# A change to a kernel

A Trainium2 kernel in raw Bass. Each change is traced through the code before it is run; then its result is given, and at the end why.

## The inputs

From the reference program:

~~~python
kernel_name = 'mk_vit_tower_d2_tok_img256_r4_98cb6f'
~~~

The reference program's inputs, by name, type and shape:

~~~text
x: float32 [64, 1, 128, 128]
L0_tok_W: float32 [7, 64]
L0_tok_b: float32 [64]
L0_attn_Wq: float32 [64, 64]
L0_attn_Wk: float32 [64, 64]
L0_attn_Wv: float32 [64, 64]
L0_attn_Wo: float32 [64, 64]
L0_ffn_ln1_w: float32 [64]
L0_ffn_ln2_w: float32 [64]
L0_ffn_wq: float32 [64, 64]
L0_ffn_wk: float32 [32, 64]
L0_ffn_wv: float32 [32, 64]
L0_ffn_wo: float32 [64, 64]
L0_ffn_router_w: float32 [8, 64]
L0_ffn_w1: float32 [8, 170, 64]
L0_ffn_w2: float32 [8, 64, 170]
L0_ffn_w3: float32 [8, 170, 64]
L1_attn_Wq: float32 [64, 256]
L1_attn_Wkv: float32 [64, 512]
L1_attn_Wout: float32 [256, 64]
L1_attn_bout: float32 [64]
L1_attn_Wg: float32 [64, 256]
L1_attn_bg: float32 [256]
L1_attn_lq1: float32 [16]
L1_attn_lk1: float32 [16]
L1_attn_lq2: float32 [16]
L1_attn_lk2: float32 [16]
L1_attn_ln_gamma: float32 [32]
L1_attn_ln_beta: float32 [32]
L1_ffn_router_w: float32 [8, 64]
L1_ffn_w1: float32 [8, 682, 64]
L1_ffn_w2: float32 [8, 64, 682]
L1_ffn_w3: float32 [8, 682, 64]
~~~

## The kernel

This version passes the check below. Parts that the changes do not touch are left out, as marked.

~~~python
import math
import numpy as np
import concourse.bass as bass
from concourse import mybir
from contextlib import ExitStack
B = 64
IMG = 128
SIDE = 8
L = SIDE * SIDE
C = 64
P = 128
NTOK = B * L
NT = NTOK // P
GT = 4
NG = NT // GT
GTOK = GT * P
# ... lines 17 to 19 left out
NE = 8
HID0, HID1 = 170, 682
NH0, HD = 4, 16
NH1 = 8
DV = 32
LAMBDA_INIT = 0.8 - 0.6 * math.exp(-0.3)
# ... lines 26 to 31 stand in the diff
        scale = n / SIDE
        centre = (np.arange(SIDE) + 0.5) * scale - 0.5
        w = np.maximum(0, 1 - np.abs(centre[None, :] - np.arange(n)[:, None]) / scale)
        return (w / w.sum(0, keepdims=True)).T
# ... lines 36 to 44 left out
    parts = {}
    def add(name, a):
        full = np.zeros((P, a.shape[1]), np.float32)
        full[:a.shape[0]] = a
        parts[name] = full
# ... lines 50 to 58 left out
    same = (p[:, None] // L == p[None, :] // L) & (p[:, None] <= p[None, :])
# ... lines 60 to 63 left out
    add("cos_sin", np.concatenate([np.tile(np.cos(angle), (NH0, 1)), np.tile(np.sin(angle), (NH0, 1))]))
# ... lines 65 to 68 left out
    add("q_sel", np.concatenate([np.eye(C), q_rot.T], 1))
    rep = np.zeros((C, C // 2))
    for h in range(NH0):
        rep[h * HD:(h + 1) * HD, (h // 2) * HD:(h // 2 + 1) * HD] = np.eye(HD)
# ... lines 73 to 78 stand in the diff
        cols[name] = (at, at + a.shape[1])
# ... lines 80 to 86 stand in the diff
            return ctx.enter_context(nc.sbuf_tensor(name, shape, dt))
        phase_sems = []
        def sem(ctx, name):
            s = ctx.enter_context(nc.semaphore(name))
            if ctx is not top:
                phase_sems.append(s)
            return s
# ... lines 94 to 101 left out
        def bc(ap, dims):
            return ap.unsqueeze(2).broadcast_to(list(ap.shape) + [dims])
        def over(ap, n):
            return ap.unsqueeze(1).broadcast_to([ap.shape[0], n, ap.shape[1]])
        PS = top.enter_context(nc.psum_tensor("PS", [P, 8, 512], F32))
        H = tile(top, "H", [P, NT, C])
        KC = tile(top, "KC", [P, sum(b - a for a, b in [cols[k] for k in cols])])
        def k(name, rows=P):
            a, b = cols[name]
            return KC[0:rows, a:b]
        ident = k("ident")
# ... lines 113 to 122 left out
        LNW = tile(top, "LNW", [C, 2])
# ... lines 124 to 129 left out
        consts_ok = sem(top, "consts_ok")
        with ExitStack() as ctx:
# ... lines 132 to 157 left out
            block = phase_block(ctx)
            @block.sync
            def _(sp):
                sp.dma_start(KC[:], d["consts"]).then_inc(consts_in, 16)
                sp.dma_start(WT[:], d["L0_tok_W"]).then_inc(consts_in, 16)
                for i in range(B // NIM):
                    sp.dma_start(IM[:, i * NIM:(i + 1) * NIM, :],
                                 d["x"][i * NIM:(i + 1) * NIM].rearrange("b r c -> r b c")).then_inc(img_in[i], 16)
                tok_rows = tok_dram.rearrange("(t p x) c -> t p (x c)", p=P, x=SIDE)
                for t in range(NG // 2):
                    sp.wait_ge(tok_ready, t + 1)
                    sp.dma_start(tok_rows[t], HT[:, t, :]).then_inc(tok_out, 16)
                sp.wait_ge(tok_out, 16 * (NG // 2))
                sp.dma_start(H[:], tok_dram.rearrange("(t p) c -> p t c", p=P)).then_inc(tok_in, 16)
                sp.wait_ge(tok_in, 16)
            @block.scalar
            def _(act):
# ... lines 175 to 191 left out
            def _(pe):
# ... lines 193 to 225 left out
            def _(dve):
                dve.wait_ge(weights_in, 16 * 18)
                nc.vector.memset(NHALF[:], -0.5).then_inc(consts_ok, 1)
                nc.vector.tensor_tensor(LP[:], LQ[:, 0::2, :], LQ[:, 1::2, :], ALU.mult).then_inc(w_step, 1)
                dve.wait_ge(w_step, 1)
                nc.vector.tensor_reduce(LS[:], LP[:], op=ALU.add, axis=AX.X).then_inc(w_step, 2)
# ... lines 232 to 238 left out
                nc.vector.tensor_reduce(VM[:], wv, op=ALU.add, axis=AX.X).then_inc(w_step, 1)
# ... lines 240 to 251 left out
                nc.vector.tensor_scalar(WV0[:], WV0R[:], LNW[:, 0:1], None, ALU.mult).then_inc(prep_done, 1)
                for t in range(NG // 2):
                    dve.wait_ge(tok_mm, t + 1)
                    nc.vector.tensor_tensor(HT[:, t, :].rearrange("p (x c) -> p x c", x=SIDE),
# ... lines 256 to 268 stand in the diff
                    tile(ctx, f"{name}_{f}", [P, STREAMS, GT]) for f in ("total", "ssq", "var", "rstd"))
                self.cen, self.sq, self.z = (tile(ctx, f"{name}_{f}", [P, STREAMS, GT, C]) for f in ("cen", "sq", "z"))
                self.total_ok, self.cen_ok, self.sq_ok, self.ssq_ok, self.var_ok, self.rstd_ok, self.z_ok = (
                    sem(ctx, f"{name}_{f}_ok") for f in ("total", "cen", "sq", "ssq", "var", "rstd", "z"))
            def centre(self, dve, s, n, src):
                nc.vector.tensor_reduce(self.total[:, s], src, op=ALU.add, axis=AX.X).then_inc(self.total_ok, 1)
                dve.wait_ge(self.total_ok, n)
                nc.vector.scalar_tensor_tensor(out=self.cen[:, s], in0=bc(self.total[:, s], C), scalar=-1.0 / C,
                                               in1=src, op0=ALU.mult, op1=ALU.add).then_inc(self.cen_ok, 1)
# ... lines 278 to 280 left out
            def variance(self, dve, s, n, eps):
                dve.wait_ge(self.sq_ok, n)
                nc.vector.tensor_reduce(self.ssq[:, s], self.sq[:, s], op=ALU.add, axis=AX.X).then_inc(self.ssq_ok, 1)
                dve.wait_ge(self.ssq_ok, n)
                nc.vector.tensor_scalar(self.var[:, s], self.ssq[:, s], 1.0 / C, eps, ALU.mult, ALU.add).then_inc(self.var_ok, 1)
# ... lines 286 to 288 left out
            def scale(self, dve, s, n):
                dve.wait_ge(self.rstd_ok, n)
                nc.vector.tensor_tensor(self.z[:, s], self.cen[:, s], bc(self.rstd[:, s], C), ALU.mult).then_inc(self.z_ok, 1)
        def tiles(a, g):
            return a[:, bass.ds(g * GT, GT), :]
        with ExitStack() as ctx:
            ln = Norm(ctx, "b_ln")
            zT = tile(ctx, "b_zT", [C, STREAMS, GTOK])
# ... lines 297 to 305 stand in the diff
                    ns = [it * STREAMS + s + 1 for s in range(STREAMS)]
                    hs = [tiles(H, it * STREAMS + s) for s in range(STREAMS)]
                    for s, n in enumerate(ns):
# ... lines 309 to 316 left out
                    for s, n in enumerate(ns):
                        dve.wait_ge(sc_mm, n)
                        nc.vector.scalar_tensor_tensor(
                            out=att[:, s], in0=PS[:, 4 * s + 3, :].rearrange("p (t l) -> p t l", l=P), scalar=0.0,
                            in1=over(k("lin_mask"), GT), op0=ALU.max, op1=ALU.mult).then_inc(att_ok, 1)
                    for s, n in enumerate(ns):
                        dve.wait_ge(ctx_mm, n)
                        nc.vector.tensor_tensor(hs[s], hs[s], PS[:, 4 * s, 0:GT * C].rearrange("p (t c) -> p t c", c=C),
                                                ALU.add).then_inc(h_ok, 1)
            @block.scalar
            def _(act):
                with act.Fori(0, NG // STREAMS) as it:
                    ns = [it * STREAMS + s + 1 for s in range(STREAMS)]
                    for s, n in enumerate(ns):
                        ln.square(act, s, n)
                    for s, n in enumerate(ns):
                        act.wait_ge(zT_mm, n)
                        nc.scalar.activation(zT[:, s], PS[0:C, 4 * s, :], ACT.Copy).then_inc(zT_ok, 1)
                    for s, n in enumerate(ns):
                        act.wait_ge(u_mm, n)
                        nc.scalar.activation(uT[:, s], PS[0:C, 4 * s + 1, :], ACT.Copy).then_inc(u_ok, 1)
            @block.gpsimd
            def _(pool):
                with pool.Fori(0, NG // STREAMS) as it:
                    for s in range(STREAMS):
                        ln.power(pool, s, it * STREAMS + s + 1)
            @block.tensor
            def _(pe):
# ... lines 345 to 371 left out
        with ExitStack() as ctx:
            ln = Norm(ctx, "c_ln")
# ... lines 374 to 383 left out
            mx = tile(ctx, "c_mx", [P, STREAMS, GT * NH0])
# ... lines 385 to 387 left out
            yT = tile(ctx, "c_yT", [C, STREAMS, GTOK])
# ... lines 389 to 393 left out
            block = phase_block(ctx)
# ... lines 395 to 397 left out
            def _(dve):
# ... lines 399 to 451 left out
            def _(act):
                with act.Fori(0, NG // STREAMS) as it:
# ... lines 454 to 459 left out
                    for s, n in enumerate(ns):
                        act.wait_ge(kr_mm, n)
                        for h in range(NH0):
                            last = nc.scalar.activation(kb[:, s, :, h, :], by_seq(PS[:, 4 * s + 3, :]), ACT.Copy,
                                                        scale=k("head_mask")[:, h:h + 1])
# ... lines 465 to 476 left out
            def _(pool):
                nc.gpsimd.memset(vb[:], 0.0).then_inc(init, 1)
                pool.wait_ge(init, 1)
                for h in range(2):
                    nc.gpsimd.memset(vb[h * L:(h + 1) * L, :, :, :, h, HD:HD + 1], 1.0).then_inc(init, 1)
                    pool.wait_ge(init, h + 2)
                with pool.Fori(0, NG // STREAMS) as it:
                    ns = [it * STREAMS + s + 1 for s in range(STREAMS)]
                    for s, n in enumerate(ns):
                        ln.power(pool, s, n)
                    for s, n in enumerate(ns):
                        pool.wait_ge(rq_ok, n)
                        nc.gpsimd.tensor_tensor(rr[:, s], rq[:, s], NHALF[:, 0:GT], ALU.pow).then_inc(rr_ok, 1)
            @block.tensor
            def _(pe):
                pe.wait_ge(init, 3)
                with pe.Fori(0, NG // STREAMS) as it:
# ... lines 494 to 510 left out
                        nc.tensor.matmul(PS[:, 4 * s + 3, :], k("fold"), k2[:, s], start=True, stop=True).then_inc(kr_mm, 1)
                    for s, n in enumerate(ns):
                        wait_apart(pe, q_ok, n)
                        pe.wait_ge(kb_ok, n)
                        for b in range(GB):
                            at = (b // 2) * NH0 * L
# ... lines 517 to 528 left out
                    for s, n in enumerate(ns):
                        pe.wait_ge(eT_ok, n)
                        pe.wait_ge(vb_ok, n)
                        for b in range(GB):
                            for m in range(2):
                                at = ((b // 2) * 2 + m) * 2 * (HD + 1)
# ... lines 535 to 543 left out
                    for s, n in enumerate(ns):
                        pe.wait_ge(yT_ok, n)
# ... lines 546 to 548 left out
                        last.then_inc(o_mm, 1)
        def features(layer):
            src = X2 if layer == 0 else H
# ... lines 552 to 559 stand in the diff
                    with dve.Fori(0, NG // STREAMS) as it:
                        ns = [it * STREAMS + s + 1 for s in range(STREAMS)]
                        gs = [it * STREAMS + s for s in range(STREAMS)]
                        for s, n in enumerate(ns):
                            if layer == 0:
                                nc.vector.tensor_copy(ln.cen[:, s], tiles(src, gs[s])).then_inc(ln.cen_ok, 1)
                            else:
                                ln.centre(dve, s, n, tiles(src, gs[s]))
                        for s, n in enumerate(ns):
# ... lines 569 to 579 stand in the diff
                @block.scalar
                def _(act):
                    with act.Fori(0, NG // STREAMS) as it:
                        ns = [it * STREAMS + s + 1 for s in range(STREAMS)]
                        for s, n in enumerate(ns):
# ... lines 585 to 594 stand in the diff
                        for s in range(STREAMS):
                            ln.power(pool, s, it * STREAMS + s + 1)
                @block.tensor
                def _(pe):
# ... lines 599 to 611 stand in the diff
                            last.then_inc(lg_mm, 1)
        def experts(layer):
# ... lines 614 to 781 stand in the diff
            ln = Norm(ctx, "e_ln")
            HP = 2 * NH1
            BLK = 2 * L
# ... lines 785 to 790 left out
            mx = tile(ctx, "e_mx", [P, 2, HP])
# ... lines 792 to 803 left out
            (init, zT_mm, zT_ok, q_mm, k_mm, g_mm, q_ok, kb_ok, tg_ok, v_mm, vb_ok, sc_mm, mx_ok, sub_ok, exp_ok, eT_mm, eT_ok,
             av_mm, rs_ok, lam_ok, o2_ok, o_ok, osq_ok, ov_ok, var_ok, or_ok, on_ok, gam_ok, bet_ok, og_ok, oT_mm, oT_ok, out_mm,
             ob_ok, h_ok) = (sem(ctx, "e_" + n) for n in names)
            block = phase_block(ctx)
# ... lines 808 to 810 left out
            def _(dve):
# ... lines 812 to 861 left out
            def _(pool):
# ... lines 863 to 913 left out
                    def turned(t):
                        act.wait_ge(eT_mm, it * GT + t + 1)
                        nc.scalar.activation(eT[:, t % 2].rearrange("p m l -> p (m l)"), PS[:, 4:6, :].rearrange("p k n -> p (k n)"),
                                             ACT.Copy).then_inc(eT_ok, 1)
# ... lines 918 to 926 left out
            def _(pe):
                pe.wait_ge(init, 4)
                with pe.Fori(0, NG) as it:
# ... lines 930 to 962 left out
                    def turn(t):
                        pe.wait_ge(exp_ok, it * GT + t + 1)
                        for m in range(NH1):
                            last = nc.tensor.transpose(PS[:, 4 + m // 4, m % 4 * P:(m % 4 + 1) * P],
                                                       sc[:, t % 2, 2 * m:2 * m + 2, :].rearrange("p h l -> p (h l)"), ident)
                        last.then_inc(eT_mm, 1)
# ... lines 969 to 1004 left out
        with ExitStack() as ctx:
            out_done = sem(ctx, "out_done")
            block = phase_block(ctx)
            @block.sync
            def _(sp):
                sp.dma_start(out.rearrange("(t p) c -> p t c", p=P), H[:]).then_inc(out_done, 16)
                sp.wait_ge(out_done, 16)
def kernel(**inputs):
    import numpy as _np
    import concourse.bacc as _bacc
    from concourse import mybir as _mybir
    from concourse.bass_utils import run_bass_kernel_spmd as _run
    a = {n: _np.asarray(v) for n, v in inputs.items()}
    consts, cols = constants()
    def rows(v):
        return _np.broadcast_to(v[None], (P,) + v.shape)
    def up_weights(w1, w3):
        ne, hid, c = w1.shape
        full = hid // P * P
        t1, t3 = w1.transpose(0, 2, 1), w3.transpose(0, 2, 1)
        last = _np.zeros((ne, c, P), w1.dtype)
        last[:, :, 0:hid - full] = t1[:, :, full:]
        last[:, :, C:C + hid - full] = t3[:, :, full:]
        one = _np.concatenate([t1[:, :, :full], t3[:, :, :full], last], 2)
        return _np.concatenate([one, one], 1)
    def down_weights(w2):
        ne, c, hid = w2.shape
        chunks = hid // P + 1
        t = _np.zeros((ne, chunks * P, c), w2.dtype)
        t[:, :hid] = w2.transpose(0, 2, 1)
        return t.reshape(ne, chunks, P, c).transpose(0, 2, 1, 3)
    host = {
        "consts": consts,
        "x": a["x"][:, 0],
        "L0_tok_W": a["L0_tok_W"],
        "L0_attn_Wq": a["L0_attn_Wq"], "L0_attn_Wk": a["L0_attn_Wk"], "L0_attn_Wv": a["L0_attn_Wv"],
        "L0_attn_WoT": a["L0_attn_Wo"].T,
        "L0_ffn_wq": a["L0_ffn_wq"], "L0_ffn_wk": a["L0_ffn_wk"],
        "L0_ffn_wvT": a["L0_ffn_wv"].T, "L0_ffn_woT": a["L0_ffn_wo"].T,
        "L1_qkv": _np.concatenate([a["L1_attn_Wq"], a["L1_attn_Wkv"]], 1),
        "L1_gate": _np.concatenate([a["L1_attn_Wg"], a["L1_attn_bg"][None]], 0),
# ... lines 1046 to 1051 stand in the diff
        "w13_0": up_weights(a["L0_ffn_w1"], a["L0_ffn_w3"]), "w2_0": down_weights(a["L0_ffn_w2"]),
        "w13_1": up_weights(a["L1_ffn_w1"], a["L1_ffn_w3"]), "w2_1": down_weights(a["L1_ffn_w2"]),
    }
# ... lines 1055 to 1064 left out
~~~

## The check

Each version is built for the chip and then run in the instruction-level simulator with its race detector on. The run must end, and the outputs must be finite and agree with the reference within bounds. A version can fail by a data race, a semaphore race, a deadlock, NaN or inf, wrong values, a read of memory that it has not written, or a refusal by the build. The simulator fills memory that was never written with NaN and refuses most reads of bytes that still belong to an earlier tile.

## Change 1, to the kernel above

~~~diff
--- before.py
+++ after.py
@@ -26,6 +26,10 @@
 LN_EPS, RMS_EPS = 1e-5, 1e-6
 WSCALE = 64.0
 STREAMS = 2
+ETOK = 256
+NET = 40
+RW_ = C + 2
+assert NET % 4 == 0 and NET * ETOK >= 2 * NTOK + (NE - 1) * ETOK
 MAPS = [(0, 0), (1, 0), (0, 1), (1, 1), (3, 2), (2, 3), (3, 3)]
 def constants():
     def resize(n):
@@ -73,6 +77,11 @@
     add("k_sel", np.concatenate([rep.T, (q_rot @ rep).T], 1))
     add("causal", np.where(p[:, None] % L >= np.arange(L)[None, :], 0.0, -1e30))
     add("head_mask", ((p[:, None] % C) // HD == np.arange(NH0)[None, :]).astype(float))
+    add("before", (p[:, None] < p[None, :]).astype(float))
+    add("ones", np.ones((P, P)))
+    add("token", p[:, None] + P * np.arange(2 * NT)[None, :])
+    add("tile_at", np.tile(ETOK * np.arange(NET, dtype=float), (P, 1)))
+    add("empty", np.concatenate([np.zeros((P, C)), 2.0 * NTOK + p[:, None], np.zeros((P, 1))], 1))
     add("first", np.tile(np.arange(NE, 0, -1.0), (P, 1)))
     cols, at = {}, 0
     for name, a in parts.items():
@@ -80,7 +89,7 @@
         at += a.shape[1]
     return np.concatenate(list(parts.values()), 1).astype(np.float32), cols
 def build(nc, d, out, cols):
-    F32, F16 = mybir.dt.float32, mybir.dt.float16
+    F32, F16, I32, U32 = mybir.dt.float32, mybir.dt.float16, mybir.dt.int32, mybir.dt.uint32
     ALU, ACT, AX = mybir.AluOpType, mybir.ActivationFunctionType, mybir.AxisListType
     with ExitStack() as top:
         def tile(ctx, name, shape, dt=F32):
@@ -256,13 +265,15 @@
                                             PS[:, t, :].rearrange("p (x c) -> p x c", x=SIDE),
                                             over(BTOK[:], SIDE), ALU.add).then_inc(tok_ready, 1)
         X2 = tile(top, "X2", [P, NT, C])
-        XS = tile(top, "XS", [P, NTOK], F16)
         LG = tile(top, "LG", [P, NT, NE])
-        GATES = tile(top, "GATES", [P, NE, NT])
-        def wait_apart(pe, what, n):
-            n = pe.snap(pe.to_reg(n))
-            pe.wait_ge(consts_ok, 1)
-            pe.wait_ge(what, n)
+        ROW = tile(top, "ROW", [P, 2, NT, RW_])
+        LNB = tile(top, "LNB", [P, 2, C])
+        XD = [nc.dram_tensor(f"rows{n}", ((NET + 1) * ETOK, RW_), F32, kind="Internal").ap() for n in range(2)]
+        YD = [nc.dram_tensor(f"outs{n}", (2 * NTOK + P, C), F32, kind="Internal").ap() for n in range(2)]
+        def wait_apart(eng, what, n):
+            n = eng.snap(eng.to_reg(n))
+            eng.wait_ge(consts_ok, 1)
+            eng.wait_ge(what, n)
         class Norm:
             def __init__(self, ctx, name):
                 self.total, self.ssq, self.var, self.rstd = (
@@ -297,9 +308,18 @@
             uT = tile(ctx, "b_uT", [C, STREAMS, GTOK])
             val = tile(ctx, "b_val", [P, STREAMS, GT, C])
             att = tile(ctx, "b_att", [P, STREAMS, GT, P])
+            filled, lnb_in = sem(ctx, "b_filled"), sem(ctx, "b_lnb_in")
             zT_mm, zT_ok, u_mm, u_ok, v_mm, v_ok, sc_mm, att_ok, ctx_mm, h_ok = (
                 sem(ctx, "b_" + n) for n in ("zT_mm", "zT_ok", "u_mm", "u_ok", "v_mm", "v_ok", "sc_mm", "att_ok", "ctx_mm", "h_ok"))
             block = phase_block(ctx)
+            @block.sync
+            def _(sp):
+                sp.dma_start(LNB[:], d["ln_rows"]).then_inc(lnb_in, 16)
+                for rows in XD:
+                    n = rows.shape[0] // P
+                    sp.dma_start(rows.rearrange("(t p) n -> p t n", p=P), over(k("empty"), n)).then_inc(filled, 16)
+                sp.wait_ge(lnb_in, 16)
+                sp.wait_ge(filled, 16 * len(XD))
             @block.vector
             def _(dve):
                 with dve.Fori(0, NG // STREAMS) as it:
@@ -552,8 +572,10 @@
             with ExitStack() as ctx:
                 nm = f"f{layer}"
                 ln = Norm(ctx, nm + "_ln")
+                zw = tile(ctx, nm + "_zw", [P, STREAMS, GT, C])
                 fT = tile(ctx, nm + "_fT", [C, STREAMS, GTOK])
-                fT_mm, fT_ok, hi_ok, lo_ok, lg_mm, lg_ok = (sem(ctx, f"{nm}_{n}") for n in ("fT_mm", "fT_ok", "hi_ok", "lo_ok", "lg_mm", "lg_ok"))
+                zw_ok, row_ok, fT_mm, fT_ok, lg_mm, lg_ok = (
+                    sem(ctx, f"{nm}_{n}") for n in ("zw_ok", "row_ok", "fT_mm", "fT_ok", "lg_mm", "lg_ok"))
                 block = phase_block(ctx)
                 @block.vector
                 def _(dve):
@@ -569,11 +591,8 @@
                             ln.variance(dve, s, n, RMS_EPS if layer == 0 else LN_EPS)
                         for s, n in enumerate(ns):
                             ln.scale(dve, s, n)
-                        for s, n in enumerate(ns):
-                            dve.wait_ge(fT_ok, n)
-                            dve.wait_ge(hi_ok, n)
-                            at = bass.ds(gs[s] * GTOK, GTOK)
-                            nc.vector.tensor_tensor(XS[C:P, at], fT[:, s], XS[0:C, at], ALU.subtract).then_inc(lo_ok, 1)
+                            dve.wait_ge(ln.z_ok, n)
+                            nc.vector.tensor_tensor(zw[:, s], ln.z[:, s], over(LNB[:, layer, :], GT), ALU.mult).then_inc(zw_ok, 1)
                         for s, n in enumerate(ns):
                             dve.wait_ge(lg_mm, n)
                             nc.vector.tensor_copy(tiles(LG, gs[s]), PS[:, 4 * s + 1, 0:GT * NE].rearrange("p (t e) -> p t e", e=NE)).then_inc(lg_ok, 1)
@@ -585,10 +604,10 @@
                             ln.square(act, s, n)
                         for s, n in enumerate(ns):
                             act.wait_ge(fT_mm, n)
-                            scale = LNW[:, 1:2] if layer == 0 else 1.0
-                            nc.scalar.activation(fT[:, s], PS[0:C, 4 * s, :], ACT.Copy, scale=scale).then_inc(fT_ok, 1)
-                            nc.scalar.activation(XS[0:C, bass.ds((it * STREAMS + s) * GTOK, GTOK)], PS[0:C, 4 * s, :], ACT.Copy,
-                                                 scale=scale).then_inc(hi_ok, 1)
+                            nc.scalar.activation(fT[:, s], PS[0:C, 4 * s, :], ACT.Copy).then_inc(fT_ok, 1)
+                            for c in range(2):
+                                last = nc.scalar.activation(ROW[:, c, bass.ds((it * STREAMS + s) * GT, GT), 0:C], zw[:, s], ACT.Copy)
+                            last.then_inc(row_ok, 1)
                 @block.gpsimd
                 def _(pool):
                     with pool.Fori(0, NG // STREAMS) as it:
@@ -599,13 +618,12 @@
                     with pe.Fori(0, NG // STREAMS) as it:
                         ns = [it * STREAMS + s + 1 for s in range(STREAMS)]
                         for s, n in enumerate(ns):
-                            wait_apart(pe, ln.z_ok, n)
+                            wait_apart(pe, zw_ok, n)
                             for t in range(GT):
-                                last = nc.tensor.transpose(PS[0:C, 4 * s, t * P:(t + 1) * P], ln.z[:, s, t, :], ident)
+                                last = nc.tensor.transpose(PS[0:C, 4 * s, t * P:(t + 1) * P], zw[:, s, t, :], ident)
                             last.then_inc(fT_mm, 1)
                         for s, n in enumerate(ns):
                             pe.wait_ge(fT_ok, n)
-                            pe.wait_ge(hi_ok, n)
                             for t in range(GT):
                                 last = nc.tensor.matmul(PS[:, 4 * s + 1, t * NE:(t + 1) * NE], fT[:, s, t * P:(t + 1) * P],
                                                         RW[:, layer, :], start=True, stop=True)
@@ -614,168 +632,248 @@
             hid = HID0 if layer == 0 else HID1
             full, rest = hid // P, hid % P
             wcols = (2 * full + 1) * P
-            if layer == 0:
-                body = [(s, j, (3 * s + 2 * j, 3 * s + 1)) for s in range(STREAMS) for j in range(full + 1)]
-            else:
-                body = [(s, j, (2 * (j % 3), 2 * (j % 3) + 1)) for s in range(STREAMS) for j in range(full + 1)]
-            NU, LAG, HB = len(body), 2, 3
-            YB, TB = 6, 7
+            units = [(j, j + 1) for j in range(0, full - 1, 2)] + [(full - 1, full)]
+            U, LAG, UN = len(units), 2, 4
+            PAIRS = 3
+            YB = 6
+            rows_dram, out_dram = XD[layer], YD[layer]
             with ExitStack() as ctx:
                 nm = f"x{layer}"
                 stage = tile(ctx, nm + "_stage", [P, 2, wcols])
-                whi = tile(ctx, nm + "_whi", [P, 2, wcols], F16)
-                wlo = tile(ctx, nm + "_wlo", [P, 2, wcols], F16)
-                w2 = tile(ctx, nm + "_w2", [P, 2, full + 1, C])
-                sil = tile(ctx, nm + "_sil", [P, HB, GTOK])
-                hid_t = tile(ctx, nm + "_hid", [P, HB, GTOK])
-                yT = tile(ctx, nm + "_yT", [P, 2, GTOK])
-                gy = tile(ctx, nm + "_gy", [P, 2, GT, C])
-                rt = {n: tile(ctx, f"{nm}_{n}", [P, NT, NE]) for n in ("e", "p", "w", "one1", "p2", "one2")}
-                rv = {n: tile(ctx, f"{nm}_{n}", [P, NT]) for n in ("mx", "sum", "m1", "m2", "wm", "den")}
-                whi_ok, wlo_ok, up_mm, sil_ok, hid_ok, y_mm, yT_ok, yt_mm, gy_ok, h_ok, r_step, r_exp, scaled = (
-                    sem(ctx, f"{nm}_{n}") for n in ("whi_ok", "wlo_ok", "up_mm", "sil_ok", "hid_ok", "y_mm", "yT_ok", "yt_mm",
-                                                     "gy_ok", "h_ok", "r_step", "r_exp", "scaled"))
-                w_in, w2_in = ([sem(ctx, f"{nm}_{n}{i}") for i in range(2)] for n in ("w_in", "w2_in"))
+                whi = tile(ctx, nm + "_whi", [P, NE * wcols], F16)
+                wlo = tile(ctx, nm + "_wlo", [P, NE * wcols], F16)
+                w2 = tile(ctx, nm + "_w2", [P, NE * (full + 1) * C])
+                xt = tile(ctx, nm + "_xt", [P, UN, 2, RW_])
+                xs = tile(ctx, nm + "_xs", [P, UN, ETOK], F16)
+                sil = tile(ctx, nm + "_sil", [P, PAIRS, 2 * ETOK])
+                hid_t = tile(ctx, nm + "_hid", [P, PAIRS, 2 * ETOK])
+                yg = tile(ctx, nm + "_yg", [P, UN, 2, C])
+                yid = tile(ctx, nm + "_yid", [P, UN, 2], U32)
+                y12 = tile(ctx, nm + "_y12", [P, 2, NT, C])
+                rt = [tile(ctx, f"{nm}_rt{n}", [P, NT, NE]) for n in range(10)]
+                rv = [tile(ctx, f"{nm}_rv{n}", [P, NT]) for n in range(6)]
+                re = [tile(ctx, f"{nm}_re{n}", [P, NE]) for n in range(4)]
+                of_tile = tile(ctx, nm + "_of_tile", [P, NET, NE])
+                ex_f = tile(ctx, nm + "_ex_f", [P, NET])
+                ex_i = tile(ctx, nm + "_ex_i", [P, NET], I32)
+                pos = tile(ctx, nm + "_pos", [P, 2, NT], U32)
+                (whi_ok, wlo_ok, r_step, r_exp, picked, counted, routed, xT_mm, hi_ok, xs_ok, up_mm, sil_ok, hid_ok, y_mm, yg_ok,
+                 pre_in, sent, y_in, done) = (
+                    sem(ctx, f"{nm}_{n}") for n in ("whi_ok", "wlo_ok", "r_step", "r_exp", "picked", "counted", "routed", "xT_mm", "hi_ok",
+                                                     "xs_ok", "up_mm", "sil_ok", "hid_ok", "y_mm", "yg_ok", "pre_in", "sent", "y_in", "done"))
+                w_in = [sem(ctx, f"{nm}_w_in{i}") for i in range(2)]
+                w2_in = sem(ctx, nm + "_w2_in")
+                x_in = [sem(ctx, f"{nm}_x_in{i}") for i in range(UN)]
+                y_out = [sem(ctx, f"{nm}_y_out{i}") for i in range(UN)]
                 block = phase_block(ctx)
-                GP = NG // STREAMS
+                seq = [(a, u) for a in range(UN) for u in range(U)]
+                def turned(a):
+                    return PS[0:C, 2 * ((a * U - 1) % PAIRS) + 1, ETOK:2 * ETOK]
                 @block.sync
                 def _(sp):
                     w13, w2d = d[f"w13_{layer}"], d[f"w2_{layer}"]
+                    sp.dma_start(w2[:].rearrange("p (e n) -> p e n", e=NE), w2d.rearrange("e p j c -> p e (j c)")).then_inc(w2_in, 16)
                     for e in range(NE):
                         if e >= 2:
                             sp.wait_ge(wlo_ok, e - 1)
                         sp.dma_start(stage[:, e % 2, :], w13[e]).then_inc(w_in[e % 2], 16)
-                        if e >= 2:
-                            sp.wait_ge(gy_ok, NG * (e - 1))
-                        sp.dma_start(w2[:, e % 2], w2d[e]).then_inc(w2_in[e % 2], 16)
+                    sp.wait_ge(sent, 16 * 2 * NT)
+                    with sp.Fori(0, NET // UN) as it:
+                        for a in range(UN):
+                            if a == 0:
+                                sp.wait_ge(done, it + 1)
+                            sp.dma_start(xt[:, a], rows_dram[bass.ds((it * UN + a) * ETOK, ETOK), :].rearrange("(b p) n -> p b n", p=P))\
+                              .then_inc(x_in[a], 16)
+                    for a in range(UN):
+                        sp.wait_ge(y_out[a], 32 * (NET // UN))
+                    sp.dma_start(y12[:].rearrange("p k t c -> p (k t) c"), out_dram[0:2 * NTOK, :].rearrange("(t p) c -> p t c", p=P))\
+                      .then_inc(y_in, 16)
                 @block.gpsimd
                 def _(pool):
-                    for e in range(NE):
-                        pool.wait_ge(whi_ok, e + 1)
-                        nc.gpsimd.tensor_scalar(stage[:, e % 2], stage[:, e % 2], WSCALE, None, ALU.mult).then_inc(scaled, 1)
-                        pool.wait_ge(scaled, e + 1)
-                        nc.gpsimd.tensor_tensor(wlo[:, e % 2], stage[:, e % 2], whi[:, e % 2], ALU.subtract).then_inc(wlo_ok, 1)
+                    pool.wait_ge(routed, 1)
+                    for c in range(2):
+                        for t in range(NT):
+                            nc.gpsimd.indirect_dma_start(
+                                out=rows_dram, out_offset=bass.IndirectOffsetOnAxis(ap=pos[:, c, t:t + 1], axis=0),
+                                in_=ROW[:, c, t, :], in_offset=None).then_inc(sent, 16)
+                    pool.wait_ge(sent, 16 * 2 * NT)
+                    with pool.Fori(0, NET // UN) as it:
+                        for a in range(UN):
+                            wait_apart(pool, yg_ok, it * UN + a + 1)
+                            for b in range(2):
+                                nc.gpsimd.indirect_dma_start(
+                                    out=out_dram, out_offset=bass.IndirectOffsetOnAxis(ap=yid[:, a, b:b + 1], axis=0),
+                                    in_=yg[:, a, b, :], in_offset=None).then_inc(y_out[a], 16)
+                    for a in range(UN):
+                        pool.wait_ge(y_out[a], 32 * (NET // UN))
                 @block.scalar
                 def _(act):
                     act.wait_ge(r_step, 2)
-                    nc.scalar.activation(rt["e"][:], rt["e"][:], ACT.Exp).then_inc(r_exp, 1)
-                    act.wait_ge(w_in[0], 16)
-                    nc.scalar.activation(whi[:, 0], stage[:, 0], ACT.Copy, scale=WSCALE).then_inc(whi_ok, 1)
+                    nc.scalar.activation(rt[0][:], rt[0][:], ACT.Exp).then_inc(r_exp, 1)
                     for e in range(NE):
-                        if e + 1 < NE:
-                            act.wait_ge(w_in[(e + 1) % 2], 16 * ((e + 1) // 2 + 1))
-                            if e >= 1:
-                                act.wait_ge(gy_ok, NG * e)
-                            nc.scalar.activation(whi[:, (e + 1) % 2], stage[:, (e + 1) % 2], ACT.Copy, scale=WSCALE).then_inc(whi_ok, 1)
-                        with act.Fori(0, GP) as it:
-                            def out_copy(s):
-                                i = it * STREAMS + s + e * NG
-                                act.wait_ge(y_mm, i + 1)
-                                nc.scalar.activation(yT[:, s], PS[:, YB, :], ACT.Copy).then_inc(yT_ok, 1)
-                            for u, (s, j, banks) in enumerate(body):
-                                q = it * NU + e * GP * NU + u
-                                act.wait_ge(up_mm, q + 1)
-                                rows = P if j < full else rest
-                                nc.scalar.activation(sil[0:rows, u % HB], PS[0:rows, banks[0], :], ACT.Silu,
-                                                     scale=1.0 / WSCALE).then_inc(sil_ok, 1)
-                                if s == 1 and j == (LAG if full >= LAG else full):
-                                    out_copy(0)
-                            out_copy(1)
+                        act.wait_ge(w_in[e % 2], 16 * (e // 2 + 1))
+                        nc.scalar.activation(whi[:, e * wcols:(e + 1) * wcols], stage[:, e % 2], ACT.Copy, scale=WSCALE).then_inc(whi_ok, 1)
+                    with act.Fori(0, NET // UN) as it:
+                        def split(a):
+                            act.wait_ge(xT_mm, it * UN + a + 1)
+                            nc.scalar.activation(xs[0:C, a], turned(a), ACT.Copy).then_inc(hi_ok, 1)
+                        split(0)
+                        for q, (a, u) in enumerate(seq):
+                            if u == U - 1 and a + 1 < UN:
+                                split(a + 1)
+                            act.wait_ge(up_mm, it * len(seq) + q + 1)
+                            nc.scalar.activation(sil[:, q % PAIRS], PS[:, 2 * (q % PAIRS), :], ACT.Silu, scale=1.0 / WSCALE).then_inc(sil_ok, 1)
                 @block.tensor
                 def _(pe):
-                    for e in range(NE):
-                        pe.wait_ge(wlo_ok, e + 1)
-                        pe.wait_ge(w2_in[e % 2], 16 * (e // 2 + 1))
-                        with pe.Fori(0, GP) as it:
-                            def up(u):
-                                s, j, banks = body[u]
-                                xs = XS[:, bass.ds((it * STREAMS + s) * GTOK, GTOK)]
-                                parts = ((banks[0], j * P), (banks[1], (full + j) * P)) if j < full else ((banks[0], 2 * full * P),)
+                    pe.wait_ge(picked, 1)
+                    both = rt[5][:].rearrange("p t e -> p (t e)")
+                    nc.tensor.matmul(PS[:, 0, 0:NT * NE], k("before"), both, start=True, stop=True)
+                    nc.tensor.matmul(PS[:, 1, 0:NT * NE], k("ones"), both, start=True, stop=True).then_inc(counted, 1)
+                    pe.wait_ge(wlo_ok, NE)
+                    pe.wait_ge(w2_in, 16)
+                    pe.wait_ge(routed, 1)
+                    with pe.Fori(0, NET // UN) as it:
+                        ex = [pe.value_load(ex_i[0:1, bass.ds(it * UN + a, 1)], min_val=0, max_val=NE - 1) for a in range(UN)]
+                        def turn(a):
+                            wait_apart(pe, x_in[a], it * 16 + 16)
+                            for b in range(2):
+                                last = nc.tensor.transpose(turned(a)[:, b * P:(b + 1) * P], xt[:, a, b, 0:C], ident)
+                            last.then_inc(xT_mm, 1)
+                        def up(q):
+                            a, u = seq[q]
+                            if u == 0:
+                                wait_apart(pe, xs_ok, it * UN + a + 1)
+                            for v, j in enumerate(units[u]):
+                                parts = ((0, j), (1, full + j)) if j < full else ((0, 2 * full),)
                                 for bank, col in parts:
-                                    nc.tensor.matmul(PS[:, bank, :], whi[:, e % 2, col:col + P], xs, start=True, stop=False)
-                                    last = nc.tensor.matmul(PS[:, bank, :], wlo[:, e % 2, col:col + P], xs, start=False, stop=True)
-                                last.then_inc(up_mm, 1)
-                            def down(u):
-                                s, j, _ = body[u]
-                                q = it * NU + e * GP * NU + u
-                                i = it * STREAMS + s + e * NG
-                                wait_apart(pe, hid_ok, q + 1)
+                                    o = PS[:, 2 * (q % PAIRS) + bank, v * ETOK:(v + 1) * ETOK]
+                                    at = ex[a] * wcols + col * P
+                                    nc.tensor.matmul(o, whi[:, bass.ds(at, P)], xs[:, a], start=True, stop=False)
+                                    last = nc.tensor.matmul(o, wlo[:, bass.ds(at, P)], xs[:, a], start=False, stop=True)
+                            last.then_inc(up_mm, 1)
+                        def down(q):
+                            a, u = seq[q]
+                            pe.wait_ge(hid_ok, it * len(seq) + q + 1)
+                            if u == 0 and a > 0:
+                                pe.wait_ge(yg_ok, it * UN + a)
+                            for v, j in enumerate(units[u]):
                                 rows = P if j < full else rest
-                                half = j % 2 * C
-                                last = nc.tensor.matmul(PS[half:half + C, YB, :], w2[0:rows, e % 2, j, :], hid_t[0:rows, u % HB, :],
-                                                        start=(j < 2), stop=(j + 2 > full))
-                                if j == full:
-                                    last.then_inc(y_mm, 1)
-                            def turn(s):
-                                i = it * STREAMS + s + e * NG
-                                pe.wait_ge(yT_ok, i + 1)
-                                if s == 1:
-                                    pe.wait_ge(gy_ok, i)
-                                for t in range(GT):
-                                    last = nc.tensor.matmul(PS[:, TB, t * C:(t + 1) * C], yT[:, s, t * P:(t + 1) * P],
-                                                            k("fold")[:, 0:C], start=True, stop=True)
-                                last.then_inc(yt_mm, 1)
-                            for u in range(LAG):
-                                up(u)
-                            for u in range(NU):
-                                if u + LAG < NU:
-                                    up(u + LAG)
-                                if u == full + 1:
-                                    turn(0)
-                                down(u)
-                            turn(1)
-                            pe.wait_ge(gy_ok, it * STREAMS + e * NG + 2)
+                                for b in range(2):
+                                    last = nc.tensor.matmul(
+                                        PS[:, YB + b, 0:C], hid_t[0:rows, q % PAIRS, v * ETOK + b * P:v * ETOK + (b + 1) * P],
+                                        w2[0:rows, bass.ds(ex[a] * ((full + 1) * C) + j * C, C)], start=(j == 0), stop=(j == full))
+                            if u == U - 1:
+                                last.then_inc(y_mm, 1)
+                        turn(0)
+                        nq = len(seq)
+                        for q in range(nq + LAG):
+                            if q < nq:
+                                up(q)
+                                if seq[q][1] == U - 1 and seq[q][0] + 1 < UN:
+                                    turn(seq[q][0] + 1)
+                            if q >= LAG:
+                                down(q - LAG)
+                        pe.wait_ge(yg_ok, it * UN + UN)
                 @block.vector
                 def _(dve):
-                    lg = LG[:]
                     r_at = [0]
                     def step(ins):
                         r_at[0] += 1
                         ins.then_inc(r_step, 1)
                         dve.wait_ge(r_step, r_at[0])
-                    step(nc.vector.tensor_reduce(rv["mx"][:], lg, op=ALU.max, axis=AX.X))
-                    step(nc.vector.tensor_tensor(rt["e"][:], lg, bc(rv["mx"][:], NE), ALU.subtract))
+                    tt, red = nc.vector.tensor_tensor, nc.vector.tensor_reduce
+                    prob, prob2, w, one1, both, cum, cum2, one2, full_pos, tmp = rt[0], rt[1], rt[2], rt[3], rt[5], rt[6], rt[7], rt[4], rt[8], rt[9]
+                    mx, m1, m2, wm, den, psum = rv
+                    step(red(mx[:], LG[:], op=ALU.max, axis=AX.X))
+                    step(tt(prob[:], LG[:], bc(mx[:], NE), ALU.subtract))
                     dve.wait_ge(r_exp, 1)
-                    step(nc.vector.tensor_reduce(rv["sum"][:], rt["e"][:], op=ALU.add, axis=AX.X))
-                    step(nc.vector.reciprocal(rv["sum"][:], rv["sum"][:]))
-                    step(nc.vector.tensor_tensor(rt["p"][:], rt["e"][:], bc(rv["sum"][:], NE), ALU.mult))
-                    def pick(prob, top, one):
-                        step(nc.vector.tensor_reduce(rv[top][:], prob[:], op=ALU.max, axis=AX.X))
-                        step(nc.vector.tensor_tensor(rt["w"][:], prob[:], bc(rv[top][:], NE), ALU.is_equal))
-                        step(nc.vector.tensor_tensor(rt["w"][:], rt["w"][:], over(k("first"), NT), ALU.mult))
-                        step(nc.vector.tensor_reduce(rv["wm"][:], rt["w"][:], op=ALU.max, axis=AX.X))
-                        step(nc.vector.tensor_tensor(rt[one][:], rt["w"][:], bc(rv["wm"][:], NE), ALU.is_equal))
-                    pick(rt["p"], "m1", "one1")
-                    step(nc.vector.scalar_tensor_tensor(out=rt["p2"][:], in0=rt["one1"][:], scalar=-2.0, in1=rt["p"][:], op0=ALU.mult, op1=ALU.add))
-                    pick(rt["p2"], "m2", "one2")
-                    step(nc.vector.tensor_tensor(rt["one1"][:], rt["one1"][:], rt["one2"][:], ALU.add))
-                    step(nc.vector.tensor_tensor(rt["p"][:], rt["p"][:], rt["one1"][:], ALU.mult))
-                    step(nc.vector.scalar_tensor_tensor(out=rv["den"][:], in0=rv["m1"][:], scalar=1e-9, in1=rv["m2"][:], op0=ALU.add, op1=ALU.add))
-                    step(nc.vector.reciprocal(rv["den"][:], rv["den"][:]))
-                    step(nc.vector.tensor_scalar(rv["den"][:], rv["den"][:], 1.0 / WSCALE, None, ALU.mult))
-                    step(nc.vector.tensor_tensor(GATES[:].rearrange("p e t -> p t e"), rt["p"][:], bc(rv["den"][:], NE), ALU.mult))
+                    step(red(psum[:], prob[:], op=ALU.add, axis=AX.X))
+                    step(nc.vector.reciprocal(psum[:], psum[:]))
+                    step(tt(prob[:], prob[:], bc(psum[:], NE), ALU.mult))
+                    def pick(src, top, one):
+                        step(red(top[:], src[:], op=ALU.max, axis=AX.X))
+                        step(tt(w[:], src[:], bc(top[:], NE), ALU.is_equal))
+                        step(tt(w[:], w[:], over(k("first"), NT), ALU.mult))
+                        step(red(wm[:], w[:], op=ALU.max, axis=AX.X))
+                        step(tt(one[:], w[:], bc(wm[:], NE), ALU.is_equal))
+                    pick(prob, m1, one1)
+                    step(nc.vector.scalar_tensor_tensor(out=prob2[:], in0=one1[:], scalar=-2.0, in1=prob[:], op0=ALU.mult, op1=ALU.add))
+                    pick(prob2, m2, one2)
+                    tt(both[:], one1[:], one2[:], ALU.add).then_inc(picked, 1)
+                    step(nc.vector.scalar_tensor_tensor(out=den[:], in0=m1[:], scalar=1e-9, in1=m2[:], op0=ALU.add, op1=ALU.add))
+                    step(nc.vector.reciprocal(den[:], den[:]))
+                    step(nc.vector.tensor_scalar(den[:], den[:], 1.0 / WSCALE, None, ALU.mult))
+                    step(tt(ROW[:, 0, :, C + 1], m1[:], den[:], ALU.mult))
+                    step(tt(ROW[:, 1, :, C + 1], m2[:], den[:], ALU.mult))
+                    dve.wait_ge(counted, 1)
+                    totals = PS[:, 1, 0:NT * NE].rearrange("p (t e) -> p t e", e=NE)
+                    step(nc.vector.tensor_copy(cum[:], totals))
+                    a, b, sh = cum, cum2, 1
+                    while sh < NT:
+                        nc.vector.tensor_copy(b[:, 0:sh, :], a[:, 0:sh, :])
+                        step(tt(b[:, sh:, :], a[:, sh:, :], a[:, :NT - sh, :], ALU.add))
+                        a, b, sh = b, a, 2 * sh
+                    cnt, tl, end, base = re
+                    step(nc.vector.tensor_scalar(tl[:], a[:, NT - 1, :], ETOK / 2 - 0.5, 1.0 / ETOK, ALU.add, ALU.mult))
+                    step(nc.vector.tensor_scalar(tl[:], tl[:], 8388608.0, None, ALU.add))
+                    step(nc.vector.tensor_scalar(tl[:], tl[:], -8388608.0, float(ETOK), ALU.add, ALU.mult))
+                    step(nc.vector.tensor_copy(end[:], tl[:]))
+                    for e in range(1, NE):
+                        step(tt(end[:, e:e + 1], end[:, e:e + 1], end[:, e - 1:e], ALU.add))
+                    step(tt(base[:], end[:], tl[:], ALU.subtract))
+                    step(tt(b[:], a[:], totals, ALU.subtract))
+                    step(tt(b[:], b[:], PS[:, 0, 0:NT * NE].rearrange("p (t e) -> p t e", e=NE), ALU.add))
+                    step(tt(full_pos[:], b[:], over(base[:], NT), ALU.add))
+                    for c, one in ((0, one1), (1, one2)):
+                        step(tt(tmp[:], one[:], full_pos[:], ALU.mult))
+                        step(red(wm[:], tmp[:], op=ALU.add, axis=AX.X))
+                        step(nc.vector.tensor_copy(pos[:, c, :], wm[:]))
+                        step(nc.vector.tensor_copy(ROW[:, c, :, C], k("token")[:, c * NT:(c + 1) * NT]))
+                    step(tt(of_tile[:], over(end[:], NET), bc(k("tile_at"), NE), ALU.is_le))
+                    step(red(ex_f[:], of_tile[:], op=ALU.add, axis=AX.X))
+                    step(nc.vector.tensor_scalar(ex_f[:], ex_f[:], NE - 1.0, None, ALU.min))
+                    nc.vector.tensor_copy(ex_i[:], ex_f[:]).then_inc(routed, 1)
                     for e in range(NE):
-                        with dve.Fori(0, GP) as it:
-                            def gated(s):
-                                i = it * STREAMS + s + e * NG
-                                dve.wait_ge(yt_mm, i + 1)
-                                gate = GATES[:, e, bass.ds((it * STREAMS + s) * GT, GT)]
-                                nc.vector.tensor_tensor(gy[:, s], PS[:, TB, 0:GT * C].rearrange("p (t c) -> p t c", c=C), bc(gate, C),
-                                                        ALU.mult).then_inc(gy_ok, 1)
-                                dve.wait_ge(gy_ok, i + 1)
-                                h = tiles(H, it * STREAMS + s)
-                                nc.vector.tensor_tensor(h, h, gy[:, s], ALU.add).then_inc(h_ok, 1)
-                            for u, (s, j, banks) in enumerate(body):
-                                q = it * NU + e * GP * NU + u
-                                dve.wait_ge(sil_ok, q + 1)
-                                if j < full:
-                                    nc.vector.tensor_tensor(hid_t[:, u % HB], sil[:, u % HB], PS[:, banks[1], :], ALU.mult).then_inc(hid_ok, 1)
-                                else:
-                                    nc.vector.tensor_tensor(hid_t[0:rest, u % HB], sil[0:rest, u % HB], PS[C:C + rest, banks[0], :],
-                                                            ALU.mult).then_inc(hid_ok, 1)
-                                if s == 1 and j == (LAG if full >= LAG else full):
-                                    gated(0)
-                            gated(1)
+                        dve.wait_ge(whi_ok, e + 1)
+                        nc.vector.scalar_tensor_tensor(out=wlo[:, e * wcols:(e + 1) * wcols], in0=stage[:, e % 2], scalar=WSCALE,
+                                                       in1=whi[:, e * wcols:(e + 1) * wcols], op0=ALU.mult, op1=ALU.subtract)\
+                            .then_inc(wlo_ok, 1)
+                    nc.vector.memset(ex_f[:, 0:1], 0.0).then_inc(done, 1)
+                    with dve.Fori(0, NET // UN) as it:
+                        def split(a):
+                            dve.wait_ge(hi_ok, it * UN + a + 1)
+                            nc.vector.tensor_tensor(xs[C:P, a], turned(a), xs[0:C, a], ALU.subtract).then_inc(xs_ok, 1)
+                        def gated(a):
+                            dve.wait_ge(y_mm, it * UN + a + 1)
+                            nc.vector.tensor_copy(yid[:, a], xt[:, a, :, C])
+                            last = nc.vector.tensor_tensor(yg[:, a], PS[:, YB:YB + 2, 0:C], bc(xt[:, a, :, C + 1], C), ALU.mult)
+                            last.then_inc(yg_ok, 1)
+                        split(0)
+                        for q, (a, u) in enumerate(seq):
+                            if u == U - 1 and a + 1 < UN:
+                                split(a + 1)
+                            dve.wait_ge(sil_ok, it * len(seq) + q + 1)
+                            last = None
+                            j, j2, w = *units[u], q % PAIRS
+                            if j2 < full:
+                                last = nc.vector.tensor_tensor(hid_t[:, w], sil[:, w], PS[:, 2 * w + 1, :], ALU.mult)
+                            else:
+                                nc.vector.tensor_tensor(hid_t[:, w, 0:ETOK], sil[:, w, 0:ETOK], PS[:, 2 * w + 1, 0:ETOK], ALU.mult)
+                                last = nc.vector.tensor_tensor(hid_t[0:rest, w, ETOK:], sil[0:rest, w, ETOK:],
+                                                               PS[C:C + rest, 2 * w, ETOK:], ALU.mult)
+                            last.then_inc(hid_ok, 1)
+                            if q >= LAG and seq[q - LAG][1] == U - 1:
+                                gated(seq[q - LAG][0])
+                        for a, u in seq[-LAG:]:
+                            if u == U - 1:
+                                gated(a)
+                        for a in range(UN):
+                            dve.wait_ge(y_out[a], it * 32 + 32)
+                        nc.vector.memset(ex_f[:, 0:1], 0.0).then_inc(done, 1)
+                    dve.wait_ge(y_in, 16)
+                    nc.vector.tensor_tensor(y12[:, 0], y12[:, 0], y12[:, 1], ALU.add).then_inc(r_step, 1)
+                    dve.wait_ge(r_step, r_at[0] + 1)
+                    nc.vector.tensor_tensor(H[:], H[:], y12[:, 0], ALU.add).then_inc(r_step, 1)
         features(0)
         experts(0)
         with ExitStack() as ctx:
@@ -1046,6 +1144,7 @@
         "L1_out": a["L1_attn_Wout"].reshape(2, P, C).transpose(1, 0, 2),
         "router": _np.stack([a["L0_ffn_router_w"].T, a["L1_ffn_router_w"].T], 1),
         "ln_w": _np.stack([a["L0_ffn_ln1_w"], a["L0_ffn_ln2_w"]], 1),
+        "ln_rows": rows(_np.stack([a["L0_ffn_ln2_w"], _np.ones(C, _np.float32)])),
         "tok_b": rows(a["L0_tok_b"]), "bout": rows(a["L1_attn_bout"]),
         "gamma": rows(a["L1_attn_ln_gamma"]), "beta": rows(a["L1_attn_ln_beta"]),
         "lam_q": rows(_np.stack([a["L1_attn_lq1"], a["L1_attn_lk1"], a["L1_attn_lq2"], a["L1_attn_lk2"]])),
~~~

### Trace

1. Hunks in order.
 - Constants: ETOK=256, NET=40, RW_=66.
 - KC columns: before, ones, token, tile_at, empty.
 - dtypes I32 and U32 named.
 - XS and GATES go. ROW [P,2,32,66], LNB, DRAM XD [10496,66] and YD [8320,64] arrive. `wait_apart` takes any engine.
 - Phase b: SP loads LNB and fills XD (lnb_in, filled).
 - features: zw, zw_ok, row_ok. hi_ok and lo_ok go.
 - experts: rewritten as routing, scatter, 40 tiles of 256 tokens, scatter back, one add into H. PSUM pairs 0-5, output banks 6 and 7.
 - Host: ln_rows.

2. Capacity. NTOK=4096 and NT=32. Padding each expert to 256 needs at most 8192+7*256=9984 rows, and NET*ETOK=10240. The fill uses 10496/128=82 row groups. In layer 1 wcols=1408, so whi and wlo take 22528 bytes each, stage 11264, w2 12288, y12 16384, rt 10240, sil and hid 12288, and the rest about 9 KB: roughly 116 KB. The named top tiles (H, X2, ROW, LG, LNB) add about 35 KB. That is far below 208 KiB.

3. features. Can DVE overwrite zw[:, s] while ACT still copies it to ROW, given that nothing waits on row_ok? In the next trip DVE reaches zw only after `dve.wait_ge(self.sq_ok, n)` and rstd_ok. sq_ok comes from an ACT square queued behind the ROW copies, and ScalarE is strict FIFO. PE's read of zw is covered by lg_mm. First trip: ACT waits fT_mm, which follows zw_ok. LNB was waited for by SP in phase b. `over(LNB[:, layer, :], GT)` is [P,4,64], matching z. The old ACT scale with ln2_w is now row 0 of ln_rows, and layer 1 gets ones. This holds.

4. Routing arithmetic. Matmul with "before" gives the sum over p<m inside a tile, and "ones" gives tile totals on every partition. The scan with sh=1,2,4,8,16 swaps five times and leaves a=cum2, b=cum. `tt(b[:], a[:], totals, ALU.subtract)` makes it exclusive, with one PSUM operand. Tile count: (c+127.5)/256 rounded by 2^23 gives 0 for c=0, 1 for c=1 and c=256, 2 for c=257. end is inclusive and base=end-tl. The expert of a tile is the number of ends <= 256*tile, capped at 7. Gates are m1*den and m2*den with den carrying 1/WSCALE, which undoes the scale left in the up product.

5. Routing sync. The small `tensor_copy(b[:, 0:sh, :], ...)` has no increment. Is it covered? The following step's instruction is behind it in DVE's FIFO and is waited for, so the next round reads finished bytes. `both` is written after one2's step and only PE reads it, after picked. ex_i goes to PE through `pe.wait_ge(routed, 1)`. The memset of ex_f has no wait of its own on the copy that reads it, but a chain covers it: the first wlo_ok increment is behind the copy, SP waits for it before it reloads stage for e=2, ACT waits for that load's w_in, and DVE waits for ACT's whi_ok before its e=2 wlo instruction, ahead of the memset. PE rewrites banks 0 and 1 only after routed, when DVE has read them.

6. Weights. SP reloads stage for e=2 after wlo_ok>=1. ACT waits w_in[e%2] at 16*(e//2+1), and DVE waits whi_ok e+1. For e=7, SP waits wlo_ok>=6, so stage slot 1 is free after e=5. Nothing is circular: DVE finishes routing before wlo, routing needs ACT's Exp, and Exp precedes ACT's whi work.

7. Main loop, layer 0: full=1, U=1, units [(0,1)]. turn(0) writes bank 5, columns 256-511. up(0) writes banks 0 and 1, then turn(1) writes bank 1 columns 256-511. Does DVE read bank 1 for hid while PE writes it? ACT runs `split(a + 1)` before Silu(q), and that waits xT_mm. DVE's hid waits sil_ok, so it comes after the transposes. up(2) takes banks 4 and 5 after xs_ok for tile 0. up(3) reuses banks 0 and 1, and down(0) before it waited hid_ok 1.

8. Layer 1: full=5, U=3, 12 units. turned(a) is always bank 5, whose right half the last unit (4,5) leaves free. A middle trip, q=5: up writes 4 and 5, turn(2) writes 5, split reads 5, then hid reads 4 and 5. ACT Silu reads bank 4 while DVE may read bank 5: different banks. up(6) on pair 0 follows down(3) at step 5. Last: q=12 and 13 run down(10) and down(11), and DVE's tail calls gated(3) once. Each `first_mm` clears a bank, but groups there are already complete. The Trainium skill's PSUM page says only the bits are cleared, so finished halves stay.

9. Output banks 6 and 7. down at u==0, a>0 waits yg_ok it*4+a, and the trip ends on yg_ok it*4+4. At layer 0 step 3, down(1) waits yg_ok 1, which gated(0) gives at DVE q=2. DVE q=2 first needs turn(3), issued by PE at step 2 before down(0). No cycle.

10. Operands. `xs[C:P, a]` is written at partition 64 from PSUM partition 0 and SBUF partition 0, so only one input is in SBUF. `sil[0:rest, ...]` against `PS[C:C+rest, ...]` is likewise one SBUF and one PSUM input. hid_t rows above 42 of the rest chunk are never read, because down slices `0:rows`. Dynamic weight slices end at 7*1408+1408=11264, inside the tile. Whether 34 register-addressed weight and w2 slices per tile fit PE's registers cannot be settled from printed lines.

11. DMA loop. `done` reaches 1 after wlo and SP waits it+1. x_in[a] reaches 16*(it+1). Each tile adds 32 to y_out[a], and DVE waits it*32+32 for all four before the next done. So xt, yg and yid are free before reuse. Last trip: it=9 gives 320=32*10, the value SP and Pool wait for. No wait can be met by half of a pair plus a later one.

12. Scatter destinations. The 64 ROW scatters go to distinct positions, each row once, and `sent`=1024 is waited for before any load. Real output rows c*4096+128t+p are each written once, so the y12 load finds all 8192 written. Padding rows carry 8192+p: distinct within one DMA, as repeats in one scatter would not be safe.

13. Do b=0 and b=1 of an all-padding tile both write rows 8192..8319? Tile 39 is always padding, since at most 39 tiles are used. The Trainium skill's DMA page states that DMAs on one queue are not ordered in completion, so these writes may overlap. Each writes 0 (x=0, gate=0), and `out_dram[0:2 * NTOK, :]` excludes those rows. The result cannot change, but a detector that follows indirect addresses and does not order one Pool queue could report it. It remains a place not closed by a line.

14. Weighing. Values, PSUM order, counts and space close. Riskiest is the repeated write of the dump rows: harmless to the output by the 0:2*NTOK slice, exposed only to a strict reading of indirect DRAM writes. Next is PE's register use. The riskiest PSUM access is the transpose into the spare half bank, closed by `split(a + 1)` standing before Silu. The forecast is a narrow pass, with a DRAM race on the dump rows as the leading alternative.

Verdict before the run: it passes the check (chance of passing: 56 in 100).

### Result

The version failed with a data race.

~~~text
RaceCondition: Single-core race (core 0)
WRITE(outs0) without proper synchronization with prior op WRITE(outs0) that updates x0_y_out3 to 16, but this WRITE only waited on x0_y_out3 >= 0. Both are SDMA packets (numbered per (queue, engine) ring, over the whole run, in the order their producers registered them): prior is packet #70 on SWDGE queue 0 (qPoolDynamic) engine 0; current is packet #71 on SWDGE queue 0 (qPoolDynamic) engine 0: same ring (engine 0), but no packet from #70 up to (not including) #71 carries DMB or WB, and a bit on the later packet itself orders nothing before it. Remedy: DMB or WB on the earlier packet (or one b [cut]
Prior Instruction I-1514 :  PL DMACopy out=[dt.float32@outs0_set:[[64, 8320], [1, 64]]] in=[dt.float32@x0_yg_set+384:[[512, 128], [1, 64]], dt.uint32@x0_yid_set+6:[[8, 128], [1, 1]], R[Pool_last_index_1512]] queue=qPoolDynamic mode=Copy oob_is_err=True cce_op=AluOpType.bypass single_packet=False ant_dge_precooked=False  update:S[x0_y_out3]+=16
Current Instruction I-1517 :  PL DMACopy out=[dt.float32@outs0_set:[[64, 8320], [1, 64]]] in=[dt.float32@x0_yg_set+448:[[512, 128], [1, 64]], dt.uint32@x0_yid_set+7:[[8, 128], [1, 1]], R[Pool_last_index_1515]] queue=qPoolDynamic mode=Copy oob_is_err=True cce_op=AluOpType.bypass single_packet=False ant_dge_precooked=False  update:S[x0_y_out3]+=16
~~~

## Trying a fix

Step 13 named it. Packets 70 and 71 are `sent`'s 64 plus 6 and 7: `it`=0, `a`=3, `b`=0 and 1, so any tile padded in both halves suffices, and neighbouring padded tiles too. A repair must order all scatters of one trip. The message is cut in its remedy.

~~~diff
--- before.py
+++ after.py
@@ -705,4 +705,5 @@
                                     out=out_dram, out_offset=bass.IndirectOffsetOnAxis(ap=yid[:, a, b:b + 1], axis=0),
                                     in_=yg[:, a, b, :], in_offset=None).then_inc(y_out[a], 16)
+                                wait_apart(pool, y_out[a], it * 32 + 16 * (b + 1))
                     for a in range(UN):
                         pool.wait_ge(y_out[a], 32 * (NET // UN))
~~~

Pool now waits for each scatter's full count before issuing the next: `it * 32 + 16`, then `it * 32 + 32`, so no two writes of `outs0` or `outs1` are in flight together, in one tile or across tiles. The DMAs wait on nothing later, so no cycle appears. DVE's count of 32 per trip is unchanged. Space does not grow. Eight more register waits on Pool per trip, and faults in later trips or in layer 1, remain the risks. Chance of passing: 77 in 100.

The patched version passed the check.

The run confirms that with each scatter's full count awaited the race is gone and no further fault shows; a chip run was not made. The patch cures the fault but adds more order than needed: scatters to distinct real rows now also wait for one another, so their overlap within a trip is given up. The sentence "A repair must order all scatters of one trip" was therefore too strong: only scatters that can name the same row need an order. Distinct ids for the padding rows of one trip, with `YD` enlarged, are another way to mend it. `add("empty", ...)` holds only 128 ids and the fill repeats them through `over(k("empty"), n)`, so both would have to change.

## Why change 1 failed

The deciding rule is settled: within one ring a write after an earlier write is not ordered, and the Trainium skill's DMA page gives the completion semaphore as the ordering. Before the change no DMA wrote expert outputs: DVE added each gated result into its own slice of `H`, so no dump rows existed. The change sends padding rows to rows 8192 + p of `YD`, and Pool issues `b` = 1 of a tile without waiting for `b` = 0, so two scatters can write the same dump row in no fixed order. On a chip (not run) the code implies no harm: every padding write is 0 and `out_dram[0:2 * NTOK, :]` never reads those rows.

The trace in hindsight. Step 13 found the repeated rows and left them open; step 14 then forecast a pass because the output slice hides them, though the check fails on an unordered pair of writes to the same row whatever the values. Step 13 also had the rule, no completion order on a queue, and step 14 set the exposure aside as only "a strict reading". Step 13 looked only at "Tile 39 is always padding". Any expert's last tile with fewer than 128 real rows has padding in both halves, and different slots of one trip can share rows too, since Pool waited only for `yg_ok` between them. Writing the ids out, 8192 + r % 128 for unused row r, beside the two wait-free `indirect_dma_start` calls would have shown this. Step 12 weighed repeats only inside one DMA. The recounted sizes, bank numbers and semaphore values of steps 2, 7, 8 and 11 hold. The PE register question of step 10 was no fault: the patched version leaves those slices unchanged and passes.

To carry over. When padded rows are scattered to dump rows, write out the destination ids across all scatters in flight: an id repeated in two DMAs, where the second is not ordered behind the first one's completion, as a wait for its full completion count orders it here, fails this check as a write-write race, even when the values are equal and never read.
